# A change to a kernel

A Trainium2 kernel in raw Bass. Each change is traced through the code before it is run; then its result is given, and at the end why.

## The inputs

From the reference program:

~~~python
kernel_name = 'mk_cond_resid_d2_seqx_r8_168db9'
~~~

The reference program's inputs, by name, type and shape:

~~~text
x: float32 [16, 128, 128]
fside_Bx8_0: float32 [16, 8]
condB_sharedgateprob: float32 [16]
itok_B_0_8: int32 [16]
L0_cond_Wg: float32 [8, 128, 512]
L0_cond_Wu: float32 [8, 128, 512]
L0_cond_Wd: float32 [8, 512, 128]
L0_cond_Sg: float32 [128, 512]
L0_cond_Su: float32 [128, 512]
L0_cond_Sd: float32 [512, 128]
L1_cond_W1: float32 [10, 128, 32]
L1_cond_b1: float32 [10, 32]
L1_cond_W2: float32 [10, 32, 128]
L1_cond_b2: float32 [10, 128]
L1_cond_gamma: float32 [10, 128]
L1_cond_beta: float32 [10, 128]
~~~

## The kernel

This version passes the check below.

~~~python
from contextlib import ExitStack
import concourse.bass as bass
from concourse import mybir
P = 128
B, S, D = 16, 128, 128
NE, F = 9, 512
CHUNKS = F // P
TILES = 4
BATCHES = B // TILES
N = BATCHES * S
A = 32
LANGS = 10
LAG = 3
LN_EPS = 1e-5
WARM_UP = 9
W_COLS = 3 * F
GX_SLOTS = 3
W_SCALE = 64.0
X_SCALE = 8.0
H_SCALE = 32.0
HIDDEN_RESCALE = H_SCALE / (W_SCALE * X_SCALE)
OUT_RESCALE = 1.0 / (W_SCALE * H_SCALE)
F32 = mybir.dt.float32
F16 = mybir.dt.float16
I32 = mybir.dt.int32
ALU = mybir.AluOpType
ACT = mybir.ActivationFunctionType
GROUPS = [(t, e) for e in range(NE) for t in (0, 1)] + [(2, e) for e in range(NE)] + [(3, e) for e in range(NE)]
STEPS = [(t, e, f) for t, e in GROUPS for f in range(CHUNKS)]
LAST = len(STEPS) - 1
DOWN_STEP = {t: max(n for n, (u, _, _) in enumerate(STEPS) if u == t) + LAG for t in range(TILES)}
JOB_AT = [DOWN_STEP[0] + 1, DOWN_STEP[0] + 21, DOWN_STEP[2] + 1]
GX_AT = {}
for g in range(2, len(GROUPS)):
    for q in range(BATCHES):
        GX_AT.setdefault(max(CHUNKS * (g - 1) - 1 + q, 0), []).append((g, q))
GX_AT[1] = [(1, 0), (1, 1)]
GX_AT[2] = [(1, 2), (1, 3)]
W_AT = {2 * CHUNKS * e + s: (e + 1, third) for e in range(NE - 1) for third, s in enumerate((2, 4, 6))}
def build(nc, xT, weights, gates, language, w1, w2b2, b1, affine, out):
    with ExitStack() as ctx:
        def sb(name, shape, dt):
            return ctx.enter_context(nc.sbuf_tensor(name, shape, dt))
        def bank(name):
            return ctx.enter_context(nc.psum_tensor(name, [P, N], F32))
        def sem(name):
            return ctx.enter_context(nc.semaphore(name))
        x_full = sb("x_full", [P, TILES * N], F32)
        x_hi = sb("x_hi", [P, TILES * N], F16)
        x_lo = sb("x_lo", [P, TILES * N], F16)
        gx_hi = sb("gx_hi", [P, GX_SLOTS * N], F16)
        gx_lo = sb("gx_lo", [P, GX_SLOTS * N], F16)
        w_full = sb("w_full", [P, NE * W_COLS], F32)
        w_hi = sb("w_hi", [P, NE * W_COLS], F16)
        w_lo = sb("w_lo", [P, NE * W_COLS], F16)
        warm = sb("warm", [P, F], F16)
        gates_in = sb("gates_in", [P, B * NE], F32)
        rest = sb("rest", [P, B], F32)
        coef = sb("coef", [P, NE * B], F32)
        silu = sb("silu", [P, 2 * N], F32)
        hidden = sb("hidden", [P, 2 * N], F32)
        h_hi = sb("h_hi", [P, CHUNKS * N], F16)
        h_lo = sb("h_lo", [P, CHUNKS * N], F16)
        ident = sb("ident", [P, P], F32)
        ids = sb("ids", [1, B], I32)
        w1_sb = sb("w1_sb", [P, BATCHES * A], F32)
        w2b2_sb = sb("w2b2_sb", [A + 1, BATCHES * D], F32)
        b1_sb = sb("b1_sb", [A, BATCHES], F32)
        affine_sb = sb("affine_sb", [P, B * 2 * D], F32)
        x2T = sb("x2T", [P, N], F32)
        adapt_h = sb("adapt_h", [A + 1, N], F32)
        x2 = sb("x2", [P, N], F32)
        x2_beta = sb("x2_beta", [P, N], F32)
        y = sb("y", [P, N], F32)
        scaled = sb("scaled", [P, N], F32)
        result = sb("result", [P, TILES * N], F32)
        stats = sb("stats", [P, BATCHES * 6], F32)
        mean_sum = sb("mean_sum", [P, BATCHES], F32)
        mean_diff = sb("mean_diff", [P, BATCHES], F32)
        dev_sum = sb("dev_sum", [P, BATCHES], F32)
        between = sb("between", [P, BATCHES], F32)
        mean = sb("mean", [P, BATCHES], F32)
        var_eps = sb("var_eps", [P, BATCHES], F32)
        rstd = sb("rstd", [P, BATCHES], F32)
        minus_half = sb("minus_half", [P, BATCHES], F32)
        gate_ps = [bank("gate_ps0"), bank("gate_ps1")]
        up_ps = [bank("up_ps0"), bank("up_ps1")]
        moe_ps = [bank("moe_ps0"), bank("moe_ps1")]
        adapt_ps = bank("adapt_ps")
        x2_ps = bank("x2_ps")
        back_ps = adapt_ps
        last_tile = TILES - 1
        last_moe_ps = moe_ps[last_tile % 2]
        tail_in_ps = [adapt_ps, moe_ps[0], x2_ps, last_moe_ps]
        tail_y_ps = gate_ps + up_ps
        gates_loaded = sem("gates_loaded")
        ids_loaded = sem("ids_loaded")
        x_loaded = [sem(f"x_loaded{t}") for t in range(TILES)]
        w0_loaded = [sem(f"w0_loaded{i}") for i in range(3)]
        w_loaded = [sem(f"w_loaded{e}") for e in range(1, NE)]
        adapter_loaded = sem("adapter_loaded")
        affine_loaded = sem("affine_loaded")
        stored = sem("stored")
        warm_ready = sem("warm_ready")
        coef_ready = sem("coef_ready")
        rest_ready = sem("rest_ready")
        x_hi_ready = sem("x_hi_ready")
        x_lo_ready = sem("x_lo_ready")
        x_rest_hi_ready = sem("x_rest_hi_ready")
        x_rest_ready = sem("x_rest_ready")
        w_hi_ready = sem("w_hi_ready")
        w_lo_ready = sem("w_lo_ready")
        gx_hi_ready = sem("gx_hi_ready")
        gx_lo_ready = sem("gx_lo_ready")
        gate_done = sem("gate_done")
        up_done = sem("up_done")
        down_done = sem("down_done")
        silu_ready = sem("silu_ready")
        hidden_ready = sem("hidden_ready")
        h_hi_ready = sem("h_hi_ready")
        h_lo_ready = sem("h_lo_ready")
        ident_zeroed = sem("ident_zeroed")
        consts_ready = sem("consts_ready")
        ones_ready = sem("ones_ready")
        x2T_ready = sem("x2T_ready")
        adapt_done = sem("adapt_done")
        x2_transposed = sem("x2_transposed")
        adapt_h_ready = sem("adapt_h_ready")
        x2_ready = sem("x2_ready")
        back_done = sem("back_done")
        y_ready = sem("y_ready")
        stats_ready = sem("stats_ready")
        halves_ready = sem("halves_ready")
        between_ready = sem("between_ready")
        mean_ready = sem("mean_ready")
        var_eps_ready = sem("var_eps_ready")
        rstd_ready = sem("rstd_ready")
        x2_beta_ready = sem("x2_beta_ready")
        scaled_ready = sem("scaled_ready")
        result_ready = sem("result_ready")
        def cols(tensor, index, width, rows=P):
            return tensor[0:rows, index * width:(index + 1) * width]
        def expert_w(tensor, e, third, f):
            return cols(tensor, (e * 3 + third) * CHUNKS + f, P)
        def gx_part(tensor, g, q):
            return cols(tensor, (g % GX_SLOTS) * BATCHES + q, S)
        gx_order = [(0, q) for q in range(BATCHES)] + [gq for n in sorted(GX_AT) for gq in GX_AT[n]]
        gx_count = {gq: i + 1 for i, gq in enumerate(gx_order)}
        block = ctx.enter_context(nc.Block())
        @block.sync
        def _(sp):
            sp.dma_start(cols(x_full, 0, N), xT[0]).then_inc(x_loaded[0], 16)
            for third in range(2):
                sp.dma_start(cols(w_full, third, F), weights[0, :, third * F:(third + 1) * F]).then_inc(w0_loaded[third], 16)
            sp.dma_start(cols(x_full, 1, N), xT[1]).then_inc(x_loaded[1], 16)
            sp.dma_start(cols(w_full, 2, F), weights[0, :, 2 * F:]).then_inc(w0_loaded[2], 16)
            for e in range(1, NE):
                sp.dma_start(cols(w_full, e, W_COLS), weights[e]).then_inc(w_loaded[e - 1], 16)
                if e in (2, 3):
                    sp.dma_start(cols(x_full, e, N), xT[e]).then_inc(x_loaded[e], 16)
            sp.wait_ge(ids_loaded, 16)
            def load_adapter(t):
                for q in range(BATCHES):
                    lang = sp.value_load(ids[0:1, t * BATCHES + q:t * BATCHES + q + 1], min_val=0, max_val=LANGS - 1)
                    one = bass.ds(lang, 1)
                    sp.dma_start(cols(w1_sb, q, A), w1[one].rearrange("l h a -> (l h) a")).then_inc(adapter_loaded, 16)
                    sp.dma_start(cols(w2b2_sb, q, D, A + 1),
                                 w2b2[one].rearrange("l a h -> (l a) h")).then_inc(adapter_loaded, 16)
                    sp.dma_start(b1_sb[:, q:q + 1], b1[one].rearrange("l a o -> (l a) o")).then_inc(adapter_loaded, 16)
            load_adapter(0)
            for b in range(B):
                lang = sp.value_load(ids[0:1, b:b + 1], min_val=0, max_val=LANGS - 1)
                sp.dma_start(cols(affine_sb, b, 2 * D),
                             affine[bass.ds(lang, 1)].to_broadcast([P, 2 * D])).then_inc(affine_loaded, 16)
            for t in range(TILES - 1):
                sp.wait_ge(back_done, t + 1)
                load_adapter(t + 1)
                sp.wait_ge(result_ready, BATCHES * (t + 1))
                sp.dma_start(out[t].rearrange("s b h -> s (b h)"), cols(result, t, N)).then_inc(stored, 16)
            sp.wait_ge(result_ready, BATCHES * last_tile + BATCHES // 2)
            sp.dma_start(out[last_tile, :, 0:BATCHES // 2].rearrange("s b h -> s (b h)"),
                         cols(result, 2 * last_tile, N // 2)).then_inc(stored, 16)
            sp.wait_ge(stored, 16 * (TILES - 1 + 2))
        @block.tensor
        def _(pe):
            def gate(n):
                t, e, f = STEPS[n]
                hi, lo, psum = expert_w(w_hi, e, 0, f), expert_w(w_lo, e, 0, f), gate_ps[n % 2][:, :]
                if f == 0 and t == 0:
                    pe.wait_ge(w_hi_ready, 3 * e + 1)
                if n > 1:
                    pe.wait_ge(silu_ready, n - 1)
                if n == 0:
                    pe.wait_ge(x_hi_ready, 1)
                nc.tensor.matmul(psum, hi, cols(x_hi, t, N), start=True, stop=False)
                if n == 0:
                    pe.wait_ge(x_lo_ready, 1)
                nc.tensor.matmul(psum, hi, cols(x_lo, t, N), start=False, stop=False)
                if f == 0 and t == 0:
                    pe.wait_ge(w_lo_ready, 3 * e + 1)
                nc.tensor.matmul(psum, lo, cols(x_hi, t, N), start=False, stop=True).then_inc(gate_done, 1)
            def up(n):
                t, e, f = STEPS[n]
                g = n // CHUNKS
                hi, lo, psum = expert_w(w_hi, e, 1, f), expert_w(w_lo, e, 1, f), up_ps[n % 2][:, :]
                if f == 0 and t == 0:
                    pe.wait_ge(w_hi_ready, 3 * e + 2)
                if f == 0:
                    pe.wait_ge(gx_hi_ready, gx_count[g, BATCHES - 1])
                if n > 1:
                    pe.wait_ge(hidden_ready, n - 1)
                nc.tensor.matmul(psum, hi, cols(gx_hi, g % GX_SLOTS, N), start=True, stop=False)
                if f == 0:
                    pe.wait_ge(gx_lo_ready, gx_count[g, BATCHES - 1])
                nc.tensor.matmul(psum, hi, cols(gx_lo, g % GX_SLOTS, N), start=False, stop=False)
                if f == 0 and t == 0:
                    pe.wait_ge(w_lo_ready, 3 * e + 2)
                nc.tensor.matmul(psum, lo, cols(gx_hi, g % GX_SLOTS, N), start=False, stop=True).then_inc(up_done, 1)
            def down(n):
                t, e, f = STEPS[n]
                hi, lo, psum = expert_w(w_hi, e, 2, f), expert_w(w_lo, e, 2, f), moe_ps[t % 2][:, :]
                if f == 0 and t == 0:
                    pe.wait_ge(w_lo_ready, 3 * e + 3)
                if f == 0 and e == 0 and t > 1:
                    pe.wait_ge(x2T_ready, t - 1)
                start, stop = e == 0 and f == 0, e == NE - 1 and f == CHUNKS - 1
                pe.wait_ge(h_hi_ready, n + 1)
                nc.tensor.matmul(psum, hi, cols(h_hi, f, N), start=start, stop=False)
                nc.tensor.matmul(psum, lo, cols(h_hi, f, N), start=False, stop=False)
                pe.wait_ge(h_lo_ready, n + 1)
                nc.tensor.matmul(psum, hi, cols(h_lo, f, N), start=False, stop=stop).then_inc(down_done, 1)
            def adapter_in(t):
                pe.wait_ge(x2T_ready, t + 1)
                pe.wait_ge(adapter_loaded, 16 * 3 * BATCHES * (t + 1))
                if t > 0:
                    pe.wait_ge(y_ready, BATCHES * t)
                    pe.wait_ge(x2_ready, t)
                for q in range(BATCHES):
                    last = nc.tensor.matmul(cols(adapt_ps, q, S, A), cols(w1_sb, q, A), cols(x2T, q, S),
                                            start=True, stop=True)
                last.then_inc(adapt_done, 1)
                pe.wait_ge(consts_ready, 1)
                for q in range(BATCHES):
                    last = nc.tensor.transpose(cols(x2_ps, q, S), cols(x2T, q, S), ident[:, :])
                last.then_inc(x2_transposed, 1)
            def adapter_back(t):
                pe.wait_ge(adapt_h_ready, BATCHES * (t + 1))
                for q in range(BATCHES):
                    last = nc.tensor.matmul(cols(back_ps, q, S), cols(adapt_h, q, S, A + 1),
                                            cols(w2b2_sb, q, D, A + 1), start=True, stop=True)
                last.then_inc(back_done, 1)
            pe.wait_ge(warm_ready, 1)
            for _ in range(WARM_UP):
                nc.tensor.matmul(moe_ps[0][:, :], warm[:, 0:P], warm[:, :], start=True, stop=True)
            gate(0)
            gate(1)
            for n in range(LAST + 1):
                t, e, f = STEPS[n]
                if f == 0 and n < 2 * CHUNKS * NE and t == 1 and e == 0 or f == 0 and n >= 2 * CHUNKS * NE and e == 0:
                    pe.wait_ge(x_rest_ready, t)
                if n > 1:
                    gate(n)
                up(n)
                if n >= LAG:
                    down(n - LAG)
                for job, at in enumerate(JOB_AT):
                    if n == at + 1:
                        adapter_in(job)
                    if n == at + 4:
                        adapter_back(job)
            for n in range(LAST + 1 - LAG, LAST + 1):
                down(n)
            pe.wait_ge(adapter_loaded, 16 * 3 * BATCHES * TILES)
            for q in range(BATCHES):
                pe.wait_ge(x2T_ready, last_tile + q + 1)
                nc.tensor.matmul(tail_in_ps[q][0:A, 0:S], cols(w1_sb, q, A), cols(x2T, q, S),
                                 start=True, stop=True).then_inc(adapt_done, 1)
            for q in range(BATCHES):
                nc.tensor.matmul(tail_y_ps[q][:, 0:D], cols(x2T, q, S), ident[:, :], start=True, stop=False,
                                 is_transpose=True)
                pe.wait_ge(adapt_h_ready, BATCHES * last_tile + q + 1)
                nc.tensor.matmul(tail_y_ps[q][:, 0:D], cols(adapt_h, q, S, A + 1), cols(w2b2_sb, q, D, A + 1),
                                 start=False, stop=True).then_inc(back_done, 1)
            pe.wait_ge(affine_loaded, 16 * B)
            for q in range(BATCHES):
                beta = slice((last_tile * BATCHES + q) * 2 * D + D, (last_tile * BATCHES + q + 1) * 2 * D)
                nc.tensor.matmul(cols(x2_ps, q, S), cols(x2T, q, S), ident[:, :], start=True, stop=False,
                                 is_transpose=True)
                last = nc.tensor.matmul(cols(x2_ps, q, S), adapt_h[A:A + 1, q * S:(q + 1) * S],
                                        affine_sb[A:A + 1, beta], start=False, stop=True)
            last.then_inc(x2_transposed, 1)
        @block.scalar
        def _(act):
            nc.scalar.preload_act_table(ACT.Silu)
            act.dma_start(gates_in[:, :], gates.to_broadcast([P, B * NE])).then_inc(gates_loaded, 16)
            act.dma_start(ids[:, :], language).then_inc(ids_loaded, 16)
            def gated_x_hi(g, q):
                t, e = GROUPS[g]
                batch = t * BATCHES + q
                if t > 0 and e == 0 and q == 0:
                    act.wait_ge(x_loaded[t], 16)
                nc.scalar.activation(gx_part(gx_hi, g, q), cols(x_full, batch, S), ACT.Copy,
                                     scale=coef[:, e * B + batch:e * B + batch + 1]).then_inc(gx_hi_ready, 1)
            def weight_hi(e, third):
                if e == 0:
                    act.wait_ge(w0_loaded[third], 16)
                elif third == 0:
                    act.wait_ge(w_loaded[e - 1], 16)
                nc.scalar.activation(cols(w_hi, 3 * e + third, F), cols(w_full, 3 * e + third, F), ACT.Copy,
                                     scale=W_SCALE).then_inc(w_hi_ready, 1)
            def silu_of(n):
                act.wait_ge(gate_done, n + 1)
                if n > 1:
                    act.wait_ge(hidden_ready, n - 1)
                nc.scalar.activation(cols(silu, n % 2, N), gate_ps[n % 2][:, :], ACT.Silu,
                                     scale=1.0 / W_SCALE).then_inc(silu_ready, 1)
            def hidden_hi(n):
                act.wait_ge(hidden_ready, n + 1)
                nc.scalar.activation(cols(h_hi, n % CHUNKS, N), cols(hidden, n % 2, N), ACT.Copy).then_inc(h_hi_ready, 1)
            def adapter_relu(t):
                act.wait_ge(adapt_done, t + 1)
                act.wait_ge(adapter_loaded, 16 * 3 * BATCHES * (t + 1))
                for q in range(BATCHES):
                    nc.scalar.activation(cols(adapt_h, q, S, A), cols(adapt_ps, q, S, A), ACT.Relu,
                                         bias=b1_sb[:, q:q + 1]).then_inc(adapt_h_ready, 1)
                act.wait_ge(x2_transposed, t + 1)
                if t > 0:
                    act.wait_ge(x2_beta_ready, t)
                    act.wait_ge(y_ready, BATCHES * t)
                nc.scalar.activation(x2[:, :], x2_ps[:, :], ACT.Copy).then_inc(x2_ready, 1)
            act.wait_ge(x_loaded[0], 16)
            nc.scalar.activation(cols(x_hi, 0, N), cols(x_full, 0, N), ACT.Copy).then_inc(x_hi_ready, 1)
            weight_hi(0, 0)
            act.wait_ge(coef_ready, 1)
            for q in range(BATCHES):
                gated_x_hi(0, q)
            weight_hi(0, 1)
            for n in range(LAST + 1):
                silu_of(n)
                if n == 0:
                    weight_hi(0, 2)
                if n > 0:
                    hidden_hi(n - 1)
                if n in W_AT:
                    weight_hi(*W_AT[n])
                for g, q in GX_AT.get(n, ()):
                    gated_x_hi(g, q)
                for job, at in enumerate(JOB_AT):
                    if n == at + 2:
                        adapter_relu(job)
            hidden_hi(LAST)
            for q in range(BATCHES):
                act.wait_ge(adapt_done, last_tile + q + 1)
                nc.scalar.activation(cols(adapt_h, q, S, A), tail_in_ps[q][0:A, 0:S], ACT.Relu,
                                     bias=b1_sb[:, q:q + 1]).then_inc(adapt_h_ready, 1)
            act.wait_ge(result_ready, BATCHES * TILES)
            act.dma_start(out[last_tile, :, BATCHES // 2:].rearrange("s b h -> s (b h)"),
                          cols(result, 2 * TILES - 1, N // 2)).then_inc(stored, 16)
        @block.vector
        def _(dve):
            def gated_x_lo(g, q):
                t, e = GROUPS[g]
                batch = t * BATCHES + q
                dve.wait_ge(gx_hi_ready, gx_count[g, q])
                nc.vector.scalar_tensor_tensor(out=gx_part(gx_lo, g, q), in0=cols(x_full, batch, S),
                                               scalar=coef[:, e * B + batch:e * B + batch + 1],
                                               in1=gx_part(gx_hi, g, q), op0=ALU.mult,
                                               op1=ALU.subtract).then_inc(gx_lo_ready, 1)
            def weight_lo(e, third):
                dve.wait_ge(w_hi_ready, 3 * e + third + 1)
                nc.vector.scalar_tensor_tensor(out=cols(w_lo, 3 * e + third, F), in0=cols(w_full, 3 * e + third, F),
                                               scalar=W_SCALE, in1=cols(w_hi, 3 * e + third, F), op0=ALU.mult,
                                               op1=ALU.subtract).then_inc(w_lo_ready, 1)
            def hidden_of(n):
                dve.wait_ge(silu_ready, n + 1)
                if n > 1:
                    dve.wait_ge(h_lo_ready, n - 1)
                dve.wait_ge(up_done, n + 1)
                nc.vector.scalar_tensor_tensor(out=cols(hidden, n % 2, N), in0=cols(silu, n % 2, N),
                                               scalar=HIDDEN_RESCALE, in1=up_ps[n % 2][:, :], op0=ALU.mult,
                                               op1=ALU.mult).then_inc(hidden_ready, 1)
            def hidden_lo(n):
                dve.wait_ge(h_hi_ready, n + 1)
                nc.vector.tensor_tensor(cols(h_lo, n % CHUNKS, N), cols(hidden, n % 2, N), cols(h_hi, n % CHUNKS, N),
                                        ALU.subtract).then_inc(h_lo_ready, 1)
            def moe_out(t):
                dve.wait_ge(down_done, DOWN_STEP[t] - LAG + 1)
                if t > 0:
                    dve.wait_ge(x2_transposed, t)
                nc.vector.scalar_tensor_tensor(out=x2T[:, :], in0=moe_ps[t % 2][:, :], scalar=OUT_RESCALE,
                                               in1=cols(x_full, t, N), op0=ALU.mult,
                                               op1=ALU.add).then_inc(x2T_ready, 1)
            def norm_stats(t, q):
                done = t * BATCHES + q + 1
                if q == 0:
                    dve.wait_ge(back_done, t + 1)
                    dve.wait_ge(x2_ready, t + 1)
                nc.vector.tensor_tensor(cols(y, q, D), cols(back_ps, q, D), cols(x2, q, D),
                                        ALU.add).then_inc(y_ready, 1)
                dve.wait_ge(y_ready, done)
                nc.vector.bn_stats(cols(stats, q, 6), cols(y, q, D)).then_inc(stats_ready, 1)
            def norm_moments(t):
                half = stats[:, :].rearrange("p (q s) -> p q s", s=6)
                mean_even, dev_even, mean_odd, dev_odd = half[:, :, 1], half[:, :, 2], half[:, :, 4], half[:, :, 5]
                dve.wait_ge(stats_ready, BATCHES * (t + 1))
                nc.vector.tensor_tensor(mean_sum[:, :], mean_even, mean_odd, ALU.add).then_inc(halves_ready, 1)
                nc.vector.tensor_tensor(mean_diff[:, :], mean_even, mean_odd, ALU.subtract).then_inc(halves_ready, 1)
                nc.vector.scalar_tensor_tensor(out=dev_sum[:, :], in0=dev_even, scalar=D * LN_EPS, in1=dev_odd,
                                               op0=ALU.add, op1=ALU.add).then_inc(halves_ready, 1)
                dve.wait_ge(halves_ready, 3 * (t + 1))
                nc.vector.tensor_scalar(mean[:, :], mean_sum[:, :], 0.5, None, ALU.mult).then_inc(mean_ready, 1)
                nc.vector.scalar_tensor_tensor(out=between[:, :], in0=mean_diff[:, :], scalar=0.25,
                                               in1=mean_diff[:, :], op0=ALU.mult,
                                               op1=ALU.mult).then_inc(between_ready, 1)
                dve.wait_ge(between_ready, t + 1)
                nc.vector.scalar_tensor_tensor(out=var_eps[:, :], in0=dev_sum[:, :], scalar=1.0 / D,
                                               in1=between[:, :], op0=ALU.mult,
                                               op1=ALU.add).then_inc(var_eps_ready, 1)
            def norm_scaled(t, q, y_q):
                gamma = cols(affine_sb, 2 * (t * BATCHES + q), D)
                nc.vector.scalar_tensor_tensor(out=cols(scaled, q, D), in0=y_q, scalar=mean[:, q:q + 1], in1=gamma,
                                               op0=ALU.subtract, op1=ALU.mult).then_inc(scaled_ready, 1)
            def norm_result(t, q, x2_beta_q):
                dve.wait_ge(rstd_ready, t + 1)
                dve.wait_ge(scaled_ready, t * BATCHES + q + 1)
                nc.vector.scalar_tensor_tensor(out=cols(result, t * BATCHES + q, D), in0=cols(scaled, q, D),
                                               scalar=rstd[:, q:q + 1], in1=x2_beta_q,
                                               op0=ALU.mult, op1=ALU.add).then_inc(result_ready, 1)
            def norm_out(t, q):
                dve.wait_ge(affine_loaded, 16 * B)
                dve.wait_ge(mean_ready, t + 1)
                norm_scaled(t, q, cols(y, q, D))
                dve.wait_ge(x2_beta_ready, t + 1)
                norm_result(t, q, cols(x2_beta, q, D))
            def job_part(t, at):
                if 5 <= at < 9:
                    norm_stats(t, at - 5)
                if at == 9:
                    norm_moments(t)
                if 11 <= at < 15:
                    norm_out(t, at - 11)
            nc.vector.memset(warm[:, :], 0.0).then_inc(warm_ready, 1)
            nc.vector.memset(adapt_h[A:A + 1, :], 1.0).then_inc(ones_ready, 1)
            dve.wait_ge(x_hi_ready, 1)
            nc.vector.tensor_tensor(cols(x_lo, 0, N), cols(x_full, 0, N), cols(x_hi, 0, N),
                                    ALU.subtract).then_inc(x_lo_ready, 1)
            weight_lo(0, 0)
            dve.wait_ge(coef_ready, 1)
            for q in range(BATCHES):
                gated_x_lo(0, q)
            weight_lo(0, 1)
            for n in range(LAST + 1):
                hidden_of(n)
                for job, at in enumerate(JOB_AT):
                    if n == at:
                        moe_out(job)
                if n == 0:
                    weight_lo(0, 2)
                if n > 0:
                    hidden_lo(n - 1)
                if n in W_AT:
                    weight_lo(*W_AT[n])
                for g, q in GX_AT.get(n, ()):
                    gated_x_lo(g, q)
                for job, at in enumerate(JOB_AT):
                    job_part(job, n - at)
            hidden_lo(LAST)
            dve.wait_ge(down_done, LAST + 1)
            for q in range(BATCHES):
                nc.vector.scalar_tensor_tensor(out=cols(x2T, q, S), in0=cols(last_moe_ps, q, S), scalar=OUT_RESCALE,
                                               in1=cols(x_full, last_tile * BATCHES + q, S), op0=ALU.mult,
                                               op1=ALU.add).then_inc(x2T_ready, 1)
            for q in range(BATCHES):
                dve.wait_ge(back_done, last_tile + q + 1)
                nc.vector.bn_stats(cols(stats, q, 6), tail_y_ps[q][:, 0:D]).then_inc(stats_ready, 1)
            norm_moments(last_tile)
            dve.wait_ge(mean_ready, TILES)
            for q in range(BATCHES):
                norm_scaled(last_tile, q, tail_y_ps[q][:, 0:D])
            dve.wait_ge(x2_transposed, TILES)
            for q in range(BATCHES):
                norm_result(last_tile, q, cols(x2_ps, q, D))
        @block.gpsimd
        def _(pool):
            pool.wait_ge(gates_loaded, 16)
            shared_in = gates_in[:, B * (NE - 1):]
            nc.gpsimd.tensor_scalar(rest[:, :], shared_in, -X_SCALE, X_SCALE, ALU.mult,
                                    ALU.add).then_inc(rest_ready, 1)
            nc.gpsimd.tensor_scalar(coef[:, (NE - 1) * B:], shared_in, X_SCALE, None, ALU.mult)
            pool.wait_ge(rest_ready, 1)
            per_expert = coef[:, 0:(NE - 1) * B].rearrange("p (e b) -> p e b", b=B)
            nc.gpsimd.tensor_tensor(per_expert, gates_in[:, 0:B * (NE - 1)].rearrange("p (b e) -> p e b", b=B),
                                    rest[:, :].rearrange("p (o b) -> p o b", o=1).to_broadcast([P, NE - 1, B]),
                                    ALU.mult).then_inc(coef_ready, 1)
            for t in range(1, TILES):
                pool.wait_ge(x_loaded[t], 16)
                nc.gpsimd.tensor_copy(cols(x_hi, t, N), cols(x_full, t, N)).then_inc(x_rest_hi_ready, 1)
                pool.wait_ge(x_rest_hi_ready, t)
                nc.gpsimd.tensor_tensor(cols(x_lo, t, N), cols(x_full, t, N), cols(x_hi, t, N),
                                        ALU.subtract).then_inc(x_rest_ready, 1)
            nc.gpsimd.memset(ident[:, :], 0.0).then_inc(ident_zeroed, 1)
            nc.gpsimd.memset(minus_half[:, :], -0.5).then_inc(ident_zeroed, 1)
            pool.wait_ge(ident_zeroed, 2)
            nc.gpsimd.affine_select(out=ident[:, :], in_=ident[:, :], compare_op=ALU.not_equal, fill=1.0, base=0,
                                    pattern=[[-1, P]], channel_multiplier=1).then_inc(consts_ready, 1)
            affine_v = affine_sb[:, :].rearrange("p (q two h) -> p q two h", two=2, h=D)
            x2_v = x2[:, :].rearrange("p (q h) -> p q h", h=D)
            x2_beta_v = x2_beta[:, :].rearrange("p (q h) -> p q h", h=D)
            pool.wait_ge(affine_loaded, 16 * B)
            for t in range(TILES):
                if t < last_tile:
                    pool.wait_ge(x2_ready, t + 1)
                    if t > 0:
                        pool.wait_ge(result_ready, BATCHES * t)
                    beta = affine_v[:, t * BATCHES:(t + 1) * BATCHES, 1]
                    nc.gpsimd.tensor_tensor(x2_beta_v, x2_v, beta, ALU.add).then_inc(x2_beta_ready, 1)
                pool.wait_ge(var_eps_ready, t + 1)
                nc.gpsimd.tensor_tensor(rstd[:, :], var_eps[:, :], minus_half[:, :], ALU.pow).then_inc(rstd_ready, 1)
_OUT = "out_dram"
def kernel(**inputs):
    import numpy as np
    import concourse.bacc as bacc
    from concourse.bass_utils import run_bass_kernel_spmd
    a = {name: np.asarray(value) for name, value in inputs.items()}
    wg = np.concatenate([a["L0_cond_Wg"], a["L0_cond_Sg"][None]])
    wu = np.concatenate([a["L0_cond_Wu"], a["L0_cond_Su"][None]])
    wd = np.concatenate([a["L0_cond_Wd"], a["L0_cond_Sd"][None]])
    wd = wd.reshape(NE, CHUNKS, P, D).transpose(0, 2, 1, 3).reshape(NE, P, F)
    arrays = {
        "xT": a["x"].reshape(TILES, N, D).transpose(0, 2, 1),
        "weights": np.concatenate([wg, wu, wd], axis=2),
        "gates": np.concatenate([a["fside_Bx8_0"].reshape(1, -1), a["condB_sharedgateprob"].reshape(1, B)], axis=1),
        "language": a["itok_B_0_8"].reshape(1, B),
        "w1": a["L1_cond_W1"],
        "w2b2": np.concatenate([a["L1_cond_W2"], a["L1_cond_b2"][:, None]], axis=1),
        "b1": a["L1_cond_b1"][:, :, None],
        "affine": np.concatenate([a["L1_cond_gamma"], a["L1_cond_beta"]], axis=1),
    }
    nc = bacc.Bacc("TRN2", target_bir_lowering=False, num_devices=1)
    args = []
    for name in list(arrays):
        arrays[name] = np.ascontiguousarray(arrays[name])
        args.append(nc.dram_tensor(name, arrays[name].shape, mybir.dt.from_np(arrays[name].dtype),
                                   kind="ExternalInput").ap())
    out = nc.dram_tensor(_OUT, (TILES, S, BATCHES, D), F32, kind="ExternalOutput").ap()
    build(nc, *args, out)
    done = run_bass_kernel_spmd(nc, [arrays], core_ids=[0])
    return done.results[0][_OUT].transpose(0, 2, 1, 3).reshape(B, S, D)
~~~

## The check

Each version is built for the chip and then run in the instruction-level simulator with its race detector on. The run must end, and the outputs must be finite and agree with the reference within bounds. A version can fail by a data race, a semaphore race, a deadlock, NaN or inf, wrong values, a read of memory that it has not written, or a refusal by the build. The simulator fills memory that was never written with NaN and refuses most reads of bytes that still belong to an earlier tile. The race detector takes semaphore waits and drains, with what follows from them, as order. Queue order serves between TensorE's matmuls and transposes, except in the row-tile case below; on another engine it does not order a compute instruction's write after an earlier compute instruction's read, whatever the distance. It also counts as data races, when nothing orders them, two engines on one PSUM bank and 32-partition quadrant, reads included; two matmuls from different row tiles of one tiling mode into one bank and quadrant; and two Pool instructions in which different Q7 cores both read or both write the same 16 partitions, the cores being counted from each operand's start partition. A wait on an engine's compute instruction covers its earlier compute instructions. Most reads of SBUF or PSUM bytes last written under another tensor's name are refused, padding included.

## Change 1, to the kernel above

~~~diff
--- before.py
+++ after.py
@@ -9,6 +9,8 @@
 BATCHES = B // TILES
 N = BATCHES * S
 A = 32
+TALL = 64
+PAIRS = BATCHES // 2
 LANGS = 10
 LAG = 3
 LN_EPS = 1e-5
@@ -63,12 +65,12 @@
         h_lo = sb("h_lo", [P, CHUNKS * N], F16)
         ident = sb("ident", [P, P], F32)
         ids = sb("ids", [1, B], I32)
-        w1_sb = sb("w1_sb", [P, BATCHES * A], F32)
-        w2b2_sb = sb("w2b2_sb", [A + 1, BATCHES * D], F32)
-        b1_sb = sb("b1_sb", [A, BATCHES], F32)
+        w1_sb = sb("w1_sb", [P, BATCHES * TALL], F32)
+        w2b2_sb = sb("w2b2_sb", [P, PAIRS * D], F32)
+        b1_sb = sb("b1_sb", [P, PAIRS], F32)
         affine_sb = sb("affine_sb", [P, B * 2 * D], F32)
         x2T = sb("x2T", [P, N], F32)
-        adapt_h = sb("adapt_h", [A + 1, N], F32)
+        adapt_h = sb("adapt_h", [P, PAIRS * S], F32)
         x2 = sb("x2", [P, N], F32)
         x2_beta = sb("x2_beta", [P, N], F32)
         y = sb("y", [P, N], F32)
@@ -88,7 +90,7 @@
         moe_ps = [bank("moe_ps0"), bank("moe_ps1")]
         adapt_ps = bank("adapt_ps")
         x2_ps = bank("x2_ps")
-        back_ps = adapt_ps
+        back_ps = [adapt_ps, x2_ps]
         last_tile = TILES - 1
         last_moe_ps = moe_ps[last_tile % 2]
         tail_in_ps = [adapt_ps, moe_ps[0], x2_ps, last_moe_ps]
@@ -121,7 +123,7 @@
         h_lo_ready = sem("h_lo_ready")
         ident_zeroed = sem("ident_zeroed")
         consts_ready = sem("consts_ready")
-        ones_ready = sem("ones_ready")
+        adapter_preset = sem("adapter_preset")
         x2T_ready = sem("x2T_ready")
         adapt_done = sem("adapt_done")
         x2_transposed = sem("x2_transposed")
@@ -142,6 +144,9 @@
             return tensor[0:rows, index * width:(index + 1) * width]
         def expert_w(tensor, e, third, f):
             return cols(tensor, (e * 3 + third) * CHUNKS + f, P)
+        def stacked(tensor, q, width, rows=TALL):
+            low = q % 2 * TALL
+            return tensor[low:low + rows, q // 2 * width:(q // 2 + 1) * width]
         def gx_part(tensor, g, q):
             return cols(tensor, (g % GX_SLOTS) * BATCHES + q, S)
         gx_order = [(0, q) for q in range(BATCHES)] + [gq for n in sorted(GX_AT) for gq in GX_AT[n]]
@@ -159,14 +164,15 @@
                 if e in (2, 3):
                     sp.dma_start(cols(x_full, e, N), xT[e]).then_inc(x_loaded[e], 16)
             sp.wait_ge(ids_loaded, 16)
+            sp.wait_ge(adapter_preset, 2)
             def load_adapter(t):
                 for q in range(BATCHES):
                     lang = sp.value_load(ids[0:1, t * BATCHES + q:t * BATCHES + q + 1], min_val=0, max_val=LANGS - 1)
                     one = bass.ds(lang, 1)
-                    sp.dma_start(cols(w1_sb, q, A), w1[one].rearrange("l h a -> (l h) a")).then_inc(adapter_loaded, 16)
-                    sp.dma_start(cols(w2b2_sb, q, D, A + 1),
+                    sp.dma_start(w1_sb[:, q * TALL:q * TALL + A], w1[one].rearrange("l h a -> (l h) a")).then_inc(adapter_loaded, 16)
+                    sp.dma_start(stacked(w2b2_sb, q, D, A + 1),
                                  w2b2[one].rearrange("l a h -> (l a) h")).then_inc(adapter_loaded, 16)
-                    sp.dma_start(b1_sb[:, q:q + 1], b1[one].rearrange("l a o -> (l a) o")).then_inc(adapter_loaded, 16)
+                    sp.dma_start(stacked(b1_sb, q, 1, A), b1[one].rearrange("l a o -> (l a) o")).then_inc(adapter_loaded, 16)
             load_adapter(0)
             for b in range(B):
                 lang = sp.value_load(ids[0:1, b:b + 1], min_val=0, max_val=LANGS - 1)
@@ -236,7 +242,7 @@
                     pe.wait_ge(y_ready, BATCHES * t)
                     pe.wait_ge(x2_ready, t)
                 for q in range(BATCHES):
-                    last = nc.tensor.matmul(cols(adapt_ps, q, S, A), cols(w1_sb, q, A), cols(x2T, q, S),
+                    last = nc.tensor.matmul(stacked(adapt_ps, q, S), cols(w1_sb, q, TALL), cols(x2T, q, S),
                                             start=True, stop=True)
                 last.then_inc(adapt_done, 1)
                 pe.wait_ge(consts_ready, 1)
@@ -244,10 +250,11 @@
                     last = nc.tensor.transpose(cols(x2_ps, q, S), cols(x2T, q, S), ident[:, :])
                 last.then_inc(x2_transposed, 1)
             def adapter_back(t):
-                pe.wait_ge(adapt_h_ready, BATCHES * (t + 1))
+                pe.wait_ge(adapt_h_ready, PAIRS * (t + 1))
+                pe.wait_ge(x2_ready, t + 1)
                 for q in range(BATCHES):
-                    last = nc.tensor.matmul(cols(back_ps, q, S), cols(adapt_h, q, S, A + 1),
-                                            cols(w2b2_sb, q, D, A + 1), start=True, stop=True)
+                    last = nc.tensor.matmul(cols(back_ps[q % 2], q // 2, D), stacked(adapt_h, q, S, A + 1),
+                                            stacked(w2b2_sb, q, D, A + 1), start=True, stop=True)
                 last.then_inc(back_done, 1)
             pe.wait_ge(warm_ready, 1)
             for _ in range(WARM_UP):
@@ -273,21 +280,22 @@
             pe.wait_ge(adapter_loaded, 16 * 3 * BATCHES * TILES)
             for q in range(BATCHES):
                 pe.wait_ge(x2T_ready, last_tile + q + 1)
-                nc.tensor.matmul(tail_in_ps[q][0:A, 0:S], cols(w1_sb, q, A), cols(x2T, q, S),
+                nc.tensor.matmul(stacked(tail_in_ps[q][:, 0:S], q % 2, S), cols(w1_sb, q, TALL), cols(x2T, q, S),
                                  start=True, stop=True).then_inc(adapt_done, 1)
             for q in range(BATCHES):
                 nc.tensor.matmul(tail_y_ps[q][:, 0:D], cols(x2T, q, S), ident[:, :], start=True, stop=False,
                                  is_transpose=True)
-                pe.wait_ge(adapt_h_ready, BATCHES * last_tile + q + 1)
-                nc.tensor.matmul(tail_y_ps[q][:, 0:D], cols(adapt_h, q, S, A + 1), cols(w2b2_sb, q, D, A + 1),
+                pe.wait_ge(adapt_h_ready, PAIRS * last_tile + q + 1)
+                nc.tensor.matmul(tail_y_ps[q][:, 0:D], stacked(adapt_h, q, S, A + 1), stacked(w2b2_sb, q, D, A + 1),
                                  start=False, stop=True).then_inc(back_done, 1)
             pe.wait_ge(affine_loaded, 16 * B)
             for q in range(BATCHES):
                 beta = slice((last_tile * BATCHES + q) * 2 * D + D, (last_tile * BATCHES + q + 1) * 2 * D)
                 nc.tensor.matmul(cols(x2_ps, q, S), cols(x2T, q, S), ident[:, :], start=True, stop=False,
                                  is_transpose=True)
-                last = nc.tensor.matmul(cols(x2_ps, q, S), adapt_h[A:A + 1, q * S:(q + 1) * S],
-                                        affine_sb[A:A + 1, beta], start=False, stop=True)
+                ones = q % 2 * TALL + A
+                last = nc.tensor.matmul(cols(x2_ps, q, S), adapt_h[ones:ones + 1, q // 2 * S:(q // 2 + 1) * S],
+                                        affine_sb[ones:ones + 1, beta], start=False, stop=True)
             last.then_inc(x2_transposed, 1)
         @block.scalar
         def _(act):
@@ -320,9 +328,9 @@
             def adapter_relu(t):
                 act.wait_ge(adapt_done, t + 1)
                 act.wait_ge(adapter_loaded, 16 * 3 * BATCHES * (t + 1))
-                for q in range(BATCHES):
-                    nc.scalar.activation(cols(adapt_h, q, S, A), cols(adapt_ps, q, S, A), ACT.Relu,
-                                         bias=b1_sb[:, q:q + 1]).then_inc(adapt_h_ready, 1)
+                for pair in range(PAIRS):
+                    nc.scalar.activation(cols(adapt_h, pair, S), cols(adapt_ps, pair, S), ACT.Relu,
+                                         bias=b1_sb[:, pair:pair + 1]).then_inc(adapt_h_ready, 1)
                 act.wait_ge(x2_transposed, t + 1)
                 if t > 0:
                     act.wait_ge(x2_beta_ready, t)
@@ -351,8 +359,8 @@
             hidden_hi(LAST)
             for q in range(BATCHES):
                 act.wait_ge(adapt_done, last_tile + q + 1)
-                nc.scalar.activation(cols(adapt_h, q, S, A), tail_in_ps[q][0:A, 0:S], ACT.Relu,
-                                     bias=b1_sb[:, q:q + 1]).then_inc(adapt_h_ready, 1)
+                nc.scalar.activation(stacked(adapt_h, q, S), stacked(tail_in_ps[q][:, 0:S], q % 2, S), ACT.Relu,
+                                     bias=stacked(b1_sb, q, 1)).then_inc(adapt_h_ready, 1)
             act.wait_ge(result_ready, BATCHES * TILES)
             act.dma_start(out[last_tile, :, BATCHES // 2:].rearrange("s b h -> s (b h)"),
                           cols(result, 2 * TILES - 1, N // 2)).then_inc(stored, 16)
@@ -395,7 +403,7 @@
                 if q == 0:
                     dve.wait_ge(back_done, t + 1)
                     dve.wait_ge(x2_ready, t + 1)
-                nc.vector.tensor_tensor(cols(y, q, D), cols(back_ps, q, D), cols(x2, q, D),
+                nc.vector.tensor_tensor(cols(y, q, D), cols(back_ps[q % 2], q // 2, D), cols(x2, q, D),
                                         ALU.add).then_inc(y_ready, 1)
                 dve.wait_ge(y_ready, done)
                 nc.vector.bn_stats(cols(stats, q, 6), cols(y, q, D)).then_inc(stats_ready, 1)
@@ -440,7 +448,6 @@
                 if 11 <= at < 15:
                     norm_out(t, at - 11)
             nc.vector.memset(warm[:, :], 0.0).then_inc(warm_ready, 1)
-            nc.vector.memset(adapt_h[A:A + 1, :], 1.0).then_inc(ones_ready, 1)
             dve.wait_ge(x_hi_ready, 1)
             nc.vector.tensor_tensor(cols(x_lo, 0, N), cols(x_full, 0, N), cols(x_hi, 0, N),
                                     ALU.subtract).then_inc(x_lo_ready, 1)
@@ -498,6 +505,8 @@
                 pool.wait_ge(x_rest_hi_ready, t)
                 nc.gpsimd.tensor_tensor(cols(x_lo, t, N), cols(x_full, t, N), cols(x_hi, t, N),
                                         ALU.subtract).then_inc(x_rest_ready, 1)
+            nc.gpsimd.memset(w1_sb[:, :], 0.0).then_inc(adapter_preset, 1)
+            nc.gpsimd.memset(b1_sb[:, :], 1.0).then_inc(adapter_preset, 1)
             nc.gpsimd.memset(ident[:, :], 0.0).then_inc(ident_zeroed, 1)
             nc.gpsimd.memset(minus_half[:, :], -0.5).then_inc(ident_zeroed, 1)
             pool.wait_ge(ident_zeroed, 2)
~~~

### Trace

1. The diff, hunk by hunk.
 - `TALL = 64` and `PAIRS = 2` are new.
 - `w1_sb` becomes [128, 256], `w2b2_sb` [128, 256], `b1_sb` [128, 2], `adapt_h` [128, 256].
 - `back_ps` becomes the two banks `adapt_ps` and `x2_ps`.
 - `ones_ready` gives way to `adapter_preset`; `stacked` maps q to partitions 0 or 64 and column block q // 2.
 - SP waits for `adapter_preset` 2 and the three adapter loads get new destinations.
 - `adapter_in`, `adapter_back` and the tail matmuls use stacked operands; `adapter_back` gains a wait on `x2_ready`.
 - The last beta matmuls read row 32 or 96.
 - ACT does two Relus per job, each over 128 partitions, and four stacked ones in the tail.
 - DVE reads `back_ps[q % 2]` and loses a memset; Pool gains two memsets.

2. Are all newly read bytes written? Pool sets `w1_sb` to 0.0 and `b1_sb` to 1.0. The loads fill columns 64q to 64q+31 of `w1_sb`, and rows 0-31 and 64-95 of `b1_sb`. For q = 3, `stacked(b1_sb, 3, 1, A)` is [64:96, 1:2]. `w2b2_sb` is filled and read at rows 0-32 and 64-96 only. Rows 32 and 96 of `adapt_h` become Relu(0 + 1) = 1, since the zero columns of `w1_sb` give 0. That replaces the removed DVE memset, whose semaphore had no waiter.

3. Could the presets land after the loads, or deadlock? `sp.wait_ge(adapter_preset, 2)` needs both increments, so both memsets are complete before `load_adapter(0)`. Pool reaches them after `x_loaded[1..3]`, which SP issued earlier. Both progress.

4. `adapter_in`: q = 0 writes `adapt_ps` [0:64, 0:128], q = 1 [64:128, 0:128], q = 2 [0:64, 128:256], q = 3 [64:128, 128:256]. K is 128, so the row tile is one and the column tile starts at 0 or 64. q = 2 has `start=True` and clears the bits of q = 0, but nothing accumulates there later. The Relu of pair 0 reads all four quadrants of columns 0-127, after `adapt_done` t+1. Partitions and bias agree.

5. `adapter_back`: `adapt_h_ready` now rises by 2 per job, and the wait is 2(t+1). q = 0 and 2 use rows 0-32 and go to `adapt_ps` blocks 0 and 1; q = 1 and 3 use rows 64-96 and go to `x2_ps` blocks 0 and 1. K = 33 takes a 64-row tile, at 0 or at 64, so the two row tiles have separate banks. The Trainium skill, on PSUM, says different row tiles must not access one bank at the same time; here they do not.

6. Does `x2_ps` still hold the transposes when q = 1 overwrites it? `pe.wait_ge(x2_ready, t + 1)` follows ACT's copy of the bank. ACT gets there at n = at + 2, from `x2_transposed` which PE gave at at + 1; PE waits at at + 4. For t > 0 the copy also needs `x2_beta_ready` t and `y_ready` 4t, both from the earlier job. No cycle appears. DVE reads either bank after `back_done`, and the next `adapter_in` waits for `y_ready` 4t before any write.

7. Reloading: `load_adapter(t + 1)` follows `back_done` t+1, which follows the Relus that read `b1_sb` and the matmuls that read the weights. Load counts per job stay 12 × 16 = 192.

8. Tail input: q = 0 `adapt_ps` [0:64], q = 1 `moe_ps[0]` [64:128], q = 2 `x2_ps` [0:64], q = 3 `moe_ps[1]` [64:128], all in columns 0-127. `stacked(tail_in_ps[q][:, 0:S], q % 2, S)` has column index 0 in both cases. For q = 3 the wait is `x2T_ready` 7, after DVE's last read of `moe_ps[1]`. For q = 0 the value 4 comes after job 2's reads on DVE. The Relu of q = 3 writes `adapt_h` [64:128, 128:256]; its count is 6 + 4 = 10, as PE awaits.

9. Tail output: each of `tail_y_ps` takes a K = 128 transpose with `start=True`, then a K = 33 matmul at row 0 or 64 that accumulates. Each q has its own bank, so row tiles 0 and 64 do not share one.

10. The beta matmuls: `ones = q % 2 * TALL + A` gives 32, 96, 32, 96. Both operands start on that partition, K = 1. The values are right: `adapt_h` is 1 there, and `affine_sb` was broadcast to all 128 partitions. Is 96 legal? The Trainium skill on TensorE lists tile positions 0/32/64/96, so the row position is allowed.

11. The bank of those matmuls is `x2_ps` for every q, with 128 output partitions, so all four quadrants. q = 0 runs from row tile 32 and q = 1 from row tile 96, both K = 1 and thus in the 32-row mode. Before the change every one of them used row 32. What orders q = 0 against q = 1? PE has no wait in this loop: `pe.wait_ge(affine_loaded, 16 * B)` stands before it, and only the last matmul increments `x2_transposed`. Disjoint columns do not help, since the hazard is by bank and quadrant.

12. Between the two stands q = 1's full-height transpose into the same bank. It shares rows with both tiles, and is in another mode, so each neighbouring pair may count as queue-ordered. Whether that carries over to the pair of tiles 32 and 96 is open: the check takes order from waits and drains, and excludes queue order across row tiles of one tiling mode on one bank and quadrant. The skill says software must synchronise different row tiles on one bank, and no wait here does. The transpose might physically separate them, which leaves some chance of a pass.

13. Weighing: addresses, counts, presets and bank reuse hold. The one place left without a closing wait is the alternation of row tiles 32 and 96 on `x2_ps` in the beta loop, which the code meets on every schedule. A data race there is the likeliest failure; if the intervening transposes count as order, the version passes.

Verdict before the run: it fails with a data race (chance of passing: 45 in 100).

### Result

The version failed with a data race.

~~~text
PsumBankConflict: PSUM bank conflict (core 0): PE WRITE(x2_ps) and the earlier PE WRITE(x2_ps) both use PSUM bank 7, partitions 0-31, and nothing orders them: the earlier instruction is PE instruction #1355 and engine PE is only synchronized with PE instructions through #1345. PSUM collision: two Tensor Engine matmuls from different row tiles (stationary operands at SBUF partitions 32 and 96, tiling mode 32x128) write the same PSUM bank quadrant (partitions 0-127 and 0-127) without ordering. The PE array runs different row tiles of one tiling mode concurrently; on trn2 this is NRT error 1004 (PSUM_COLLISION) at 4 or more fp32 columns per matmul and silently wrong sums at 1-2 columns.
Prior Instruction I-2771 :  PE Matmult out=[dt.float32@x2_ps_set:[[512, 128], [1, 128]]] in=[dt.float32@affine_sb_set+134272:[[4096, 1], [1, 128]], dt.float32@adapt_h_set+8192:[[256, 1], [1, 128]]] start_tensor_calc=False stop_tensor_calc=True tile_size=(32, 128) tile_position=(32, 0) 
Current Instruction I-2773 :  PE Matmult out=[dt.float32@x2_ps_set+128:[[512, 128], [1, 128]]] in=[dt.float32@affine_sb_set+396672:[[4096, 1], [1, 128]], dt.float32@adapt_h_set+24576:[[256, 1], [1, 128]]] start_tensor_calc=False stop_tensor_calc=True tile_size=(32, 128) tile_position=(96, 0) 
~~~

## Trying a fix

Step 11 found it: offsets 8192 and 24576 of `adapt_h` are rows 32 and 96 at 256 columns, q = 0 and q = 1 of the beta loop, unordered on `x2_ps`. `ones = q % 2 * TALL + A` caused it; the repair tried here keeps one row tile.

~~~diff
--- before.py
+++ after.py
@@ -294,7 +294,6 @@
                 nc.tensor.matmul(cols(x2_ps, q, S), cols(x2T, q, S), ident[:, :], start=True, stop=False,
                                  is_transpose=True)
-                ones = q % 2 * TALL + A
-                last = nc.tensor.matmul(cols(x2_ps, q, S), adapt_h[ones:ones + 1, q // 2 * S:(q // 2 + 1) * S],
-                                        affine_sb[ones:ones + 1, beta], start=False, stop=True)
+                last = nc.tensor.matmul(cols(x2_ps, q, S), adapt_h[A:A + 1, q // 2 * S:(q // 2 + 1) * S],
+                                        affine_sb[A:A + 1, beta], start=False, stop=True)
             last.then_inc(x2_transposed, 1)
         @block.scalar
~~~

All four beta matmuls now use row tile 32, as before the change, so queue order serves among them. Row 32 of `adapt_h` holds ones in both column blocks, and `affine_sb` has each beta on every partition. The wait for count 10 already covers the tail Relus. No count or space changes. The stacked matmuls at rows 0 and 64 keep separate banks; only an error in the final values could still show. Chance of passing: 94 in 100.

The patched version passed the check.

The run confirms that, with every beta matmul on row tile 32, the check finds neither a race nor wrong values; the patched version was not run on a chip. The patch cures the fault: it removes the second row tile and adds no wait. It gives up only the beta loop's use of row 96, which each odd q still uses for its bias in the stacked matmuls.

## Why change 1 failed

The deciding rule is the one that the Trainium skill gives on PSUM: different row tiles may not access one bank at the same time, and software must order them. The check likewise excludes queue order between matmuls from different row tiles of one tiling mode into one bank and quadrant. Before the change, `A` was the start partition of each K = 1 matmul, so one row tile served the whole loop and queue order was enough.

On a chip the same page gives error 1004 for such an overlap at 4 or more columns, here 128. Whether the transpose keeps the two apart there was not run.

The trace in hindsight. The verdict named the right failure, at 45 in 100 for a pass. Step 11 decided it. Step 12 left open whether the transpose between the two matmuls counts as order; the message settles that for the checker, which still reports the pair. Whether it separates them physically stays open. Recounted, these hold: `adapter_loaded` 12 × 16 = 192 per job in step 7, and in step 8 `adapt_h_ready` 6 + 4 = 10 and `x2T_ready` 3 + 3 + 1 = 7. The patched version keeps the presets and bank reuse of steps 3 to 9 and passes.

To carry over. When operands of small-K matmuls move to other start partitions, list row tile, output bank and output quadrants for each matmul, and look for a wait or a drain between any two row tiles of one mode on one bank and quadrant. A full-height transpose issued between them did not serve as that order in this check.
